# A change to a kernel

A Trainium2 kernel in raw Bass. Each change is traced through the code before it is run; then its result is given, and at the end why.

## The inputs

The reference program's inputs, by name, type and shape:

~~~text
x: float32 [8, 256, 128]
ctx_1024: float32 [8, 256, 128]
mask_BxS2_bf1: bool [8, 256]
L0_xattn_w_q: float32 [128, 128]
L0_xattn_w_k: float32 [128, 128]
L0_xattn_w_v: float32 [128, 128]
L0_xattn_w_o: float32 [128, 128]
L0_ffn_w_gate: int32 [384, 128]
L0_ffn_w_up: int32 [384, 128]
L0_ffn_w_down: int32 [128, 384]
~~~

## The kernel

This version passes the check below. Parts that the changes do not touch are left out, as marked.

~~~python
from contextlib import ExitStack
import concourse.bass as bass
from concourse import mybir
F32 = mybir.dt.float32
BF16 = mybir.dt.bfloat16
I32 = mybir.dt.int32
U8 = mybir.dt.uint8
ALU = mybir.AluOpType
ACT = mybir.ActivationFunctionType
AX = mybir.AxisListType
P = 128
HEADS = 16
DK = 8
PARTS = 3
PRODUCTS = 6
Q_GROUPS = ((2, 1, 3), (1, 4, 2), (0, 1, 1))
K_GROUPS = ((0, 1, 3), (3, 2, 2), (4, 1, 1))
SPREAD = DK * PRODUCTS
MASK_ROW = SPREAD
SHIFT_ROW = MASK_ROW + 1
MAX_ROWS = MASK_ROW + 1
ROWS = SHIFT_ROW + 2
HALF_ROWS = 64
RING = 16
LANES = 4
QUADS = HEADS // LANES
VCOLS = 32
V_RING = 4
WEIGHT_SCALE = 1.0 / 127.0
EPS = 1e-5
ONES_PAIR = 1.0 + 0x3F80 / 2.0**23
def build(nc, x, ctxT, mask, wkq_in, wvo_in, wff_in, out):
    _, B, TT, D = x.shape
    S = TT * P
    HALF = HEADS // 2
    CH = 3
    LAST = B - 1
    SCALE = float(DK) ** -0.5
    with ExitStack() as ctx:
        def sb(name, shape, dt):
            return ctx.enter_context(nc.sbuf_tensor(name, shape, dt))
        def bank(name):
            return ctx.enter_context(nc.psum_tensor(name, [P, 512], F32))
        def sem(name):
            return ctx.enter_context(nc.semaphore(name))
        score_bank = [bank(f"score_bank{i}") for i in range(2)]
        max_bank = [bank(f"max_bank{i}") for i in range(2)]
        pv_bank, post_bank, ffn_bank, prep_bank = (bank(f"{n}_bank") for n in ("pv", "post", "ffn", "prep"))
        k_rows = [nc.dram_tensor(f"k_rows{b}", [SPREAD, HEADS * S], BF16, kind="Internal") for b in range(B)]
        q_rows = [nc.dram_tensor(f"q_rows{b}", [SPREAD, HEADS * S], BF16, kind="Internal") for b in range(B)]
        ident = sb("ident", [P, P], F32)
        ident_bf = sb("ident_bf", [P, P], BF16)
        minus_half = sb("minus_half", [P, B * TT], F32)
        wkq = sb("wkq", [P, 2, D], F32)
        wvo = sb("wvo", [P, 2, D], F32)
        wff_int = sb("wff_int", [P, CH * 3, P], I32)
        wff = sb("wff", [P, CH * 3, P], F32)
        mask_u8 = sb("mask_u8", [B, S], U8)
        mask_f = sb("mask_f", [B, S], F32)
        mask_bias = sb("mask_bias", [B, S], BF16)
        x_all = sb("x_all", [P, B, TT, D], F32)
        ctx_all = sb("ctx_all", [P, B, S], F32)
        x1 = sb("x1", [P, B, TT, D], F32)
        y = sb("y", [P, B, TT, D], F32)
        q_ops = [sb(f"q_ops{i}", [P, HEADS, S], BF16) for i in range(2)]
        k_ops = [sb(f"k_ops{i}", [P, HEADS, S], BF16) for i in range(2)]
        v_ops = [sb(f"v_ops{i}", [P, TT, HEADS // 2, 2, VCOLS], F32) for i in range(V_RING)]
        kq_f = sb("kq_f", [P, 2 * S], F32)
        kq_rest = sb("kq_rest", [P, 2 * S], F32)
        kq_parts = sb("kq_parts", [P, 2, PARTS, 2 * S], BF16)
        stats1 = sb("stats1", [P, B, TT, 6], F32)
        moments1 = sb("moments1", [P, B, TT, 2], F32)
        var1 = sb("var1", [P, B * TT], F32)
        rstd1 = sb("rstd1", [P, B * TT], F32)
        xn1 = sb("xn1", [P, TT, D], F32)
        xn1_t = sb("xn1_t", [P, S], F32)
        stats2 = sb("stats2", [P, TT, 6], F32)
        moments2 = sb("moments2", [P, TT, 2], F32)
        var2 = sb("var2", [P, TT], F32)
        rstd2 = sb("rstd2", [P, TT], F32)
        xn2 = sb("xn2", [P, TT, D], F32)
        xn2_t = sb("xn2_t", [P, S], F32)
        neg_max = sb("neg_max", [P, 2, TT, HEADS], F32)
        max_parts = sb("max_parts", [P, 2, TT, 2, HALF], BF16)
        max_t = [sb(f"max_t{g}", [2 * HALF, S], BF16) for g in range(2)]
        probs = sb("probs", [P, RING, TT, S], F32)
        pv_t = sb("pv_t", [P, 2, S], F32)
        recip = sb("recip", [P, 4 * LANES, 2], F32)
        attn = sb("attn", [P, TT, 2, LANES, 2, DK], F32)
        attn_t = sb("attn_t", [P, S], F32)
        tanh = sb("tanh", [P, 2, S], F32)
        gated = sb("gated", [P, 2, S], F32)
        hidden = sb("hidden", [P, 2, CH, S], F32)
        x_in = [sem(f"x_in{i}") for i in range(3)]
        ctx_in = [sem(f"ctx_in{i}") for i in range(4)]
        wkq_loaded, wvo_loaded, wff_loaded, mask_loaded = (sem(f"{w}_loaded") for w in ("wkq", "wvo", "wff", "mask"))
        k_bounced = [sem(f"k_bounced{b}") for b in range(B)]
        q_bounced = [sem(f"q_bounced{b}") for b in range(B)]
        k_spread = [sem(f"k_spread{b}") for b in range(B)]
        q_spread = [sem(f"q_spread{b}") for b in range(B)]
# ... lines 101 to 106 left out
        v_zero23, v_filled23 = sem("v_zero23"), sem("v_filled23")
# ... lines 108 to 118 left out
        xn1_t_ready, xn2_t_ready, attn_t_ready = sem("xn1_t_ready"), sem("xn2_t_ready"), sem("attn_t_ready")
        v_ready, max_t_ready, tanh_ready = sem("v_ready"), sem("max_t_ready"), sem("tanh_ready")
        max_done = sem("max_done")
        stats1_done, moments1_done, var1_done = sem("stats1_done"), sem("moments1_done"), sem("var1_done")
# ... lines 123 to 133 left out
        def rows(ops, b, n):
            first = HALF_ROWS * (b % 2)
            return ops[(b // 2) % 2][first:first + n]
        def x_wait(eng, b):
            eng.wait_ge(x_in[min(b, 2)], 16)
        def ctx_wait(eng, b):
            eng.wait_ge(ctx_in[(0, 1, 2, 2, 3, 3, 3, 3)[b]], 16)
        def from_dram(eng, b, side):
            dram, ops, wrote, landed = ((q_rows, q_ops, q_bounced, q_spread), (k_rows, k_ops, k_bounced, k_spread))[side]
            eng.wait_ge(wrote[b], 16 * PARTS)
            if b >= 4:
                eng.wait_ge(scores_ready, HEADS * (b - 3))
            eng.dma_start(rows(ops, b, SPREAD).rearrange("r h s -> r (h s)"), dram[b].ap()).then_inc(landed[b], 16)
        def half_from_dram(eng, side, g):
            dram, ops, landed = ((q_rows, q_ops, q_half), (k_rows, k_ops, k_half))[side]
            eng.dma_start(rows(ops, 0, SPREAD)[:, HALF * g:HALF * (g + 1)].rearrange("r h s -> r (h s)"),
                          dram[0].ap()[:, HALF * S * g:HALF * S * (g + 1)]).then_inc(landed[g], 16)
        def spread_mask(eng, b):
            first = HALF_ROWS * (b % 2) + MASK_ROW
            eng.dma_start(k_ops[(b // 2) % 2][first:first + 1],
                          mask_bias[b:b + 1, :].rearrange("o (n s) -> o n s", n=1).broadcast_to([1, HEADS, S]))\
                .then_inc(k_spread[b], 16)
        @block.sync
        def _(sp):
            def to_dram(b, side, part):
                dram, groups, landed = ((q_rows, Q_GROUPS, q_bounced), (k_rows, K_GROUPS, k_bounced))[side]
                first, stride, n = groups[part]
                of = kq_parts[:, b % 2, part, S * (1 - side):S * (2 - side)]
                to = dram[b].ap()
                row = HEADS * S
                sp.dma_start(bass.AP(to.tensor, first * DK * row, [(S, P), (stride * DK * row, n), (1, S)]),
                             bass.AP(of.tensor, of.offset, [of.ap[0], (0, n), of.ap[1]])).then_inc(landed[b], 16)
            def spread_shift(b, g):
                first = HALF_ROWS * (b % 2) + SHIFT_ROW
                sp.wait_ge(max_t_ready, 2 * b + g + 1)
                sp.dma_start(q_ops[(b // 2) % 2][first:first + 2, HALF * g:HALF * (g + 1)], max_t[g][:, :])\
                    .then_inc(shift_spread[b][g], 16)
            def store(b):
                sp.wait_ge(y_done, b + 1)
                sp.dma_start(out[:, b], y[:, b]).then_inc(stored, 16)
# ... lines 174 to 196 left out
            from_dram(sp, 1, 1)
            spread_mask(sp, 1)
            from_dram(sp, 1, 0)
            sp.dma_start(wff_int[:, :, :], wff_in).then_inc(wff_loaded, 16)
            spread_shift(0, 0)
            sp.dma_start(ctx_all[:, 4:B], ctxT[:, 4:B]).then_inc(ctx_in[3], 16)
            for b in range(B):
                spread_shift(b, 1)
                if b + 2 < B:
                    for side in (1, 0):
                        for part, done in enumerate((part1_done, part2_done, part3_done)):
                            sp.wait_ge(done, b + 1)
                            to_dram(b + 2, side, part)
                if b >= 3:
                    store(b - 3)
                if b + 2 < B:
                    if b == 0:
                        sp.wait_ge(k_filled[1], 1)
                        sp.wait_ge(q_filled[1], 1)
                    from_dram(sp, b + 2, 1)
                    spread_mask(sp, b + 2)
                    from_dram(sp, b + 2, 0)
                if b + 1 < B:
                    spread_shift(b + 1, 0)
            for b in range(B - 3, LAST):
                store(b)
            for t in range(TT):
                sp.wait_ge(y_done, B + t)
                sp.dma_start(out[:, LAST, t], y[:, LAST, t]).then_inc(stored, 16)
            sp.wait_ge(stored, 16 * (B + 1))
        @block.tensor
        def _(pe):
            def scores(b, k, t):
                n = HEADS * b + k
                if t == 0:
                    if k % HALF == 0:
                        pe.wait_ge(shift_spread[b][k // HALF], 16)
                    if n >= 2:
                        pe.wait_ge(probs_ready, n - 1)
                mm = pe.matmul(score_bank[k % 2][:, t * S:(t + 1) * S], rows(k_ops, b, ROWS)[:, k, t * P:(t + 1) * P],
                               rows(q_ops, b, ROWS)[:, k, :], start=True, stop=True)
                if t == TT - 1:
                    mm.then_inc(scores_ready, 1)
            def max_scores(b, k, t):
                n = HEADS * b + k
                if t == 0:
                    if b == 0 and k % HALF == 0:
                        pe.wait_ge(k_spread[0], 16)
                        pe.wait_ge(k_half[k // HALF], 16)
                        pe.wait_ge(q_half[k // HALF], 16)
                    elif k == 0:
                        pe.wait_ge(k_spread[b], 32)
                        pe.wait_ge(q_spread[b], 16)
                    if n >= 2:
                        pe.wait_ge(max_done, n - 1)
                mm = pe.matmul(max_bank[k % 2][:, t * S:(t + 1) * S],
                               rows(q_ops, b, MAX_ROWS)[:, k, t * P:(t + 1) * P],
                               rows(k_ops, b, MAX_ROWS)[:, k, :], start=True, stop=True)
                if t == TT - 1:
                    mm.then_inc(max_scores_ready, 1)
            def turn_xn1(b, to):
                pe.wait_ge(xn1_done, b + 1)
                for t in range(TT):
                    mm = pe.transpose(to[:, t * P:(t + 1) * P], xn1[:, t], ident[:, :])
                mm.then_inc(xn1_turned, 1)
            def project_k(b, to):
                ctx_wait(pe, b)
                return pe.matmul(to, wkq[:, 0], ctx_all[:, b], start=True, stop=True)
            def project_q(b, to):
                pe.wait_ge(xn1_t_ready, b + 1)
                return pe.matmul(to, wkq[:, 1], xn1_t[:, :], start=True, stop=True)
            def project_v(b, to):
                for t in range(TT):
                    mm = pe.matmul(to[:, t * P:(t + 1) * P], ctx_all[:, b, t * P:(t + 1) * P], wvo[:, 0],
                                   start=True, stop=True)
                mm.then_inc(v_proj, 1)
            def turn_max(b, g, to):
                pe.wait_ge(max_part2, 2 * b + g + 1)
                turned = to[:, :].bitcast(BF16)
                for t in range(TT):
                    mm = pe.transpose(turned[0:2 * HALF, t * P:(t + 1) * P],
                                      max_parts[:, g, t].rearrange("p i h -> p (i h)"), ident_bf[:, :])
                mm.then_inc(max_turned, 1)
            def times_v(b, quad, to):
                pe.wait_ge(probs_ready, HEADS * b + LANES * (quad + 1))
                if quad == 0:
                    pe.wait_ge(v_ready, b + 1)
                    if b:
                        pe.wait_ge(pv_copied, b)
                g, s = quad // 2, quad % 2
                for t in range(TT):
                    for lane in range(LANES):
                        mm = pe.matmul(to[VCOLS * lane:VCOLS * (lane + 1), g * S:(g + 1) * S],
                                       v_ops[b % V_RING][:, t, LANES * g + lane, s],
                                       probs[:, (LANES * quad + lane) % RING, t],
                                       start=t == 0 and (quad == 0 or (b == LAST and quad == 2)),
                                       stop=t == TT - 1 and (quad == QUADS - 1 or (b == LAST and quad == 1)),
                                       skip_group_check=True)
                mm.then_inc(pv_done, 1)
            def turn_pv(b):
                pe.wait_ge(pv_copied, b + 1)
                if b == 0:
                    pe.wait_ge(max_t_ready, 1)
                else:
                    pe.wait_ge(xn2_t_ready, b)
                for t in range(TT):
                    for g in range(2):
                        n = 2 * t + g
                        mm = pe.transpose(post_bank[:, n * P:(n + 1) * P], pv_t[:, g, t * P:(t + 1) * P], ident[:, :])
                mm.then_inc(pv_turned, 1)
            def turn_pv_half(b, g):
                pe.wait_ge(pv_copied, b + g + 1)
                if g == 0:
                    pe.wait_ge(xn2_t_ready, b)
                else:
                    pe.wait_ge(attn_done, b + 1)
                for t in range(TT):
                    n = 2 * t + g
                    mm = pe.transpose(post_bank[:, n * P:(n + 1) * P], pv_t[:, g, t * P:(t + 1) * P], ident[:, :])
                mm.then_inc(pv_turned, 1)
            def turn_attn(b):
                pe.wait_ge(attn_done, b + (1 if b < LAST else 2))
                for t in range(TT):
                    mm = pe.transpose(post_bank[:, t * P:(t + 1) * P],
                                      attn[:, t].rearrange("p g l s d -> p (g l s d)"), ident[:, :])
                mm.then_inc(attn_turned, 1)
            def project_attn(b):
                pe.wait_ge(attn_t_ready, b + 1)
                for t in range(TT):
                    mm = pe.matmul(post_bank[:, t * P:(t + 1) * P], attn_t[:, t * P:(t + 1) * P], wvo[:, 1],
                                   start=True, stop=True)
                mm.then_inc(attn_proj, 1)
            def turn_xn2(b):
                pe.wait_ge(xn2_done, b + 1)
                for t in range(TT):
                    mm = pe.transpose(post_bank[:, t * P:(t + 1) * P], xn2[:, t], ident[:, :])
                mm.then_inc(xn2_turned, 1)
            def project_gate(b, c, to):
                pe.wait_ge(xn2_t_ready, b + 1)
                return pe.matmul(to[:, 0:S], wff[:, 2 * c], xn2_t[:, :], start=True, stop=True)
            def project_up(b, c, to):
                pe.matmul(to[:, S:2 * S], wff[:, 2 * c + 1], xn2_t[:, :], start=True, stop=True).then_inc(gate_up, 1)
            def project_gate_up(b, c, to):
                project_gate(b, c, to)
                project_up(b, c, to)
            def project_down(b, t, to):
                pe.wait_ge(hidden_done, CH * (b + 1))
                for c in range(CH):
                    mm = pe.matmul(to[:, t * P:(t + 1) * P], hidden[:, b % 2, c, t * P:(t + 1) * P], wff[:, 2 * CH + c],
                                   start=c == 0, stop=c == CH - 1)
                if t == TT - 1:
                    mm.then_inc(down_done, 1)
            def project_down_by_chunk(b, to):
                for c in range(CH):
                    pe.wait_ge(hidden_done, CH * b + c + 1)
                    for t in range(TT):
                        mm = pe.matmul(to[t][:, 0:P], hidden[:, b % 2, c, t * P:(t + 1) * P], wff[:, 2 * CH + c],
                                       start=c == 0, stop=c == CH - 1)
                        if c == CH - 1:
                            mm.then_inc(down_done, 1)
            def both(b, k):
                for n in (k, k + 1):
                    for t in range(TT):
                        scores(b, n, t)
                        if b < LAST:
                            max_scores(b + 1, n, t)
            def keep_warm(n, to):
                for _ in range(n):
                    pe.matmul(to[:, 0:P], ident_bf[:, :], ident_bf[:, :], start=True, stop=True)
            def max_head(b, k):
                for t in range(TT):
                    max_scores(b, k, t)
            pe.wait_ge(ident_ready, 2)
            keep_warm(18, pv_bank)
            pe.wait_ge(wkq_loaded, 16)
            project_k(0, score_bank[0][:, 0:S]).then_inc(k_proj, 1)
            project_k(1, max_bank[0][:, 0:S]).then_inc(k_proj, 1)
            keep_warm(16, pv_bank)
            turn_xn1(0, score_bank[1])
            keep_warm(6, pv_bank)
            project_q(0, ffn_bank[:, 0:S]).then_inc(q_proj, 1)
            pe.wait_ge(wvo_loaded, 16)
            project_v(0, post_bank)
            turn_xn1(1, prep_bank)
            keep_warm(6, pv_bank)
            project_q(1, score_bank[1][:, 0:S]).then_inc(q_proj, 1)
            pe.wait_ge(v_ready, 1)
            project_v(1, post_bank)
            keep_warm(40, pv_bank)
            pe.wait_ge(k_rest, 2)
            for k in range(HEADS):
                max_head(0, k)
                keep_warm(4, pv_bank)
                if k == 3:
                    turn_xn1(2, prep_bank)
                if k == 6:
                    pe.wait_ge(xn1_t_ready, 3)
                    project_k(2, prep_bank[:, 0:S])
                    project_q(2, prep_bank[:, S:2 * S]).then_inc(kq_proj, 1)
                if k == 9:
                    pe.wait_ge(v_ready, 2)
                    turn_max(0, 0, post_bank)
                if k == 11:
                    pe.wait_ge(kq_copied, 1)
                    turn_xn1(3, prep_bank)
                if k == 14:
                    pe.wait_ge(xn1_t_ready, 4)
                    project_k(3, prep_bank[:, 0:S])
                    project_q(3, prep_bank[:, S:2 * S]).then_inc(kq_proj, 1)
            pe.wait_ge(q_rest, 2)
            for b in range(LAST):
                prep = b < B - 4
                both(b, 0)
                if b == 0:
                    keep_warm(8, post_bank)
                if b >= 2:
                    turn_xn2(b - 2)
                if b == 0:
                    pe.wait_ge(kq_copied, 2)
                elif b + 2 < B:
                    pe.wait_ge(v_ready, b + 3)
                else:
                    pe.wait_ge(max_t_ready, 2 * b + 1)
                turn_max(b, 1, prep_bank)
                if b >= 1:
                    times_v(b - 1, 3, pv_bank)
                both(b, 2)
                if b == 0:
                    keep_warm(4, post_bank)
                    pe.wait_ge(max_t_ready, 2)
                    project_v(2, prep_bank)
                elif prep:
                    pe.wait_ge(max_t_ready, 2 * b + 2)
                    turn_xn1(b + 4, prep_bank)
                if b >= 3:
                    project_down(b - 3, 0, ffn_bank)
                    project_down(b - 3, 1, ffn_bank)
                both(b, 4)
                if b == 0:
                    keep_warm(4, post_bank)
                    pe.wait_ge(v_ready, 3)
                    turn_xn1(4, prep_bank)
                if b >= 1:
                    turn_pv(b - 1)
                if b >= 2:
                    if b >= 3:
                        pe.wait_ge(y_done, b - 2)
                    else:
                        pe.wait_ge(wff_ready, 1)
                    project_gate_up(b - 2, 0, ffn_bank)
                both(b, 6)
                if prep:
                    pe.wait_ge(xn1_t_ready, b + 5)
                    project_k(b + 4, prep_bank[:, 0:S])
                    project_q(b + 4, prep_bank[:, S:2 * S]).then_inc(kq_proj, 1)
                if b >= 1:
                    turn_attn(b - 1)
                both(b, 8)
                times_v(b, 0, pv_bank)
                if prep:
                    pe.wait_ge(kq_copied, b + 3)
                else:
                    pe.wait_ge(max_t_ready, 2 * b + 2)
                turn_max(b + 1, 0, prep_bank)
                if b >= 1:
                    project_attn(b - 1)
                both(b, 10)
                if b == 0:
                    keep_warm(8, post_bank)
                if b >= 2:
                    pe.wait_ge(hidden_done, CH * (b - 2) + 1)
                    project_gate_up(b - 2, 1, ffn_bank)
                both(b, 12)
                times_v(b, 1, pv_bank)
                if b + 3 < B:
                    pe.wait_ge(max_t_ready, 2 * b + 3)
                    project_v(b + 3, prep_bank)
                both(b, 14)
                if b >= 2:
                    pe.wait_ge(hidden_done, CH * (b - 2) + 2)
                    project_gate_up(b - 2, 2, ffn_bank)
                times_v(b, 2, pv_bank)
            b = LAST
            both(b, 0)
            turn_xn2(b - 2)
            pe.wait_ge(max_t_ready, 2 * b + 1)
            turn_max(b, 1, prep_bank)
            times_v(b - 1, 3, pv_bank)
            both(b, 2)
            turn_pv(b - 1)
            project_down(b - 3, 0, ffn_bank)
            project_down(b - 3, 1, ffn_bank)
            both(b, 4)
            turn_attn(b - 1)
            pe.wait_ge(max_done, HEADS * B)
            project_gate_up(b - 2, 0, max_bank[0])
            both(b, 6)
            project_attn(b - 1)
            project_gate_up(b - 2, 1, max_bank[1])
            both(b, 8)
            times_v(b, 0, pv_bank)
            pe.wait_ge(y_done, b - 2)
            project_gate_up(b - 2, 2, ffn_bank)
            both(b, 10)
            turn_xn2(b - 1)
            times_v(b, 1, pv_bank)
            both(b, 12)
            times_v(b, 2, prep_bank)
            both(b, 14)
            turn_pv_half(b, 0)
            pe.wait_ge(hidden_done, CH * (b - 2) + 1)
            project_gate_up(b - 1, 0, max_bank[0])
            times_v(b, 3, prep_bank)
            pe.wait_ge(hidden_done, CH * (b - 2) + 2)
            project_gate_up(b - 1, 1, max_bank[1])
            turn_pv_half(b, 1)
            pe.wait_ge(hidden_done, CH * (b - 2) + 3)
            project_gate_up(b - 1, 2, ffn_bank)
            turn_attn(b)
            project_down(b - 2, 0, pv_bank)
            project_attn(b)
            project_down(b - 2, 1, pv_bank)
            project_down(b - 1, 0, prep_bank)
            turn_xn2(b)
            project_down(b - 1, 1, prep_bank)
            pe.wait_ge(probs_ready, HEADS * B)
            project_gate(b, 0, score_bank[0]).then_inc(gate_last, 1)
            project_up(b, 0, score_bank[1])
            project_gate(b, 1, max_bank[0]).then_inc(gate_last, 1)
            project_up(b, 1, max_bank[1])
            project_gate(b, 2, ffn_bank).then_inc(gate_last, 1)
            project_up(b, 2, post_bank)
            pe.wait_ge(y_done, b - 1)
            project_down_by_chunk(b, (pv_bank, score_bank[0]))
        @block.scalar
        def _(act):
            def exp(b, k):
                n = HEADS * b + k
                if k % LANES == 0 and n >= RING:
                    act.wait_ge(pv_done, n // LANES - RING // LANES + 1)
                act.wait_ge(scores_ready, n + 1)
                act.activation(probs[:, k % RING].rearrange("p t s -> p (t s)"), score_bank[k % 2][:, :], ACT.Exp,
                               scale=SCALE).then_inc(probs_ready, 1)
            def copy_max_t(b, g, of):
                act.wait_ge(max_turned, 2 * b + g + 1)
                if b:
                    act.wait_ge(shift_spread[b - 1][g], 16)
                act.activation(max_t[g][:, :], of[:, :].bitcast(BF16)[0:2 * HALF, 0:S], ACT.Copy)\
                    .then_inc(max_t_ready, 1)
            def copy_pv(b):
                act.wait_ge(pv_done, QUADS * (b + 1))
                if b:
                    act.wait_ge(pv_turned, b)
                act.activation(pv_t[:, :, :].rearrange("p g s -> p (g s)"), pv_bank[:, :], ACT.Copy)\
                    .then_inc(pv_copied, 1)
            def copy_pv_half(b, g, of):
                act.wait_ge(pv_done, QUADS * b + 2 * (g + 1))
                act.wait_ge(pv_turned, b)
                act.activation(pv_t[:, g], of[:, g * S:(g + 1) * S], ACT.Copy).then_inc(pv_copied, 1)
            def copy_attn_t(b):
                act.wait_ge(attn_turned, b + 1)
                if b:
                    act.wait_ge(attn_proj, b)
                act.activation(attn_t[:, :], post_bank[:, 0:S], ACT.Copy).then_inc(attn_t_ready, 1)
            def copy_xn1_t(b, of):
                act.wait_ge(xn1_turned, b + 1)
                if b:
                    if b <= 2:
                        act.wait_ge(q_proj, b)
                    else:
                        act.wait_ge(kq_proj, b - 2)
                act.activation(xn1_t[:, :], of[:, 0:S], ACT.Copy).then_inc(xn1_t_ready, 1)
            def copy_xn2_t(b):
                act.wait_ge(xn2_turned, b + 1)
                if b:
                    act.wait_ge(gate_up, CH * b)
                act.activation(xn2_t[:, :], post_bank[:, 0:S], ACT.Copy).then_inc(xn2_t_ready, 1)
            def copy_kq(b):
                act.wait_ge(kq_proj, b - 1)
                if b > 2:
                    act.wait_ge(rest_done, b - 2)
                act.activation(kq_f[:, :], prep_bank[:, :], ACT.Copy).then_inc(kq_copied, 1)
            def part1(b, part, proj, of, lo, done):
                act.wait_ge(proj, b + 1)
                act.activation(kq_parts[:, b, part, lo:lo + S], of, ACT.Copy).then_inc(done, 1)
            def place_v(b, of):
                act.wait_ge(v_proj, b + 1)
                if b < 2:
                    act.wait_ge(v_filled, b + 1)
                elif b < V_RING:
                    act.wait_ge(v_filled23, b - 1)
                else:
                    act.wait_ge(pv_done, QUADS * (b - V_RING + 1))
                to = v_ops[b % V_RING][:, :, :, :, :]
                act.activation(bass.AP(to.tensor, to.offset, [to.ap[0], (2 * VCOLS, TT * HEADS // 2), (VCOLS + DK, 2),
                                                              (1, DK)]),
                               of[:, 0:TT * D].rearrange("p (n s d) -> p n s d", s=2, d=DK), ACT.Copy)\
                    .then_inc(v_ready, 1)
            def fill_v(i):
                to = v_ops[i][:, :, :, :, :]
                act.activation(to.rearrange("p t n s c -> p (t n s c)"),
                               ident[:, 0:1].broadcast_to([P, TT * HEADS * VCOLS]), ACT.Copy, scale=0.0)\
                    .then_inc(v_zero23, 1)
                act.wait_ge(v_zero23, i - 1)
                act.activation(bass.AP(to.tensor, to.offset + 2 * DK, [to.ap[0], (2 * VCOLS, TT * HEADS // 2),
                                                                       (VCOLS + 1, 2)]),
                               ident[:, 0:1].rearrange("p (a b) -> p a b", a=1).broadcast_to([P, TT * HEADS // 2, 2]),
                               ACT.Copy, bias=1.0, scale=0.0).then_inc(v_filled23, 1)
            def gate_tanh(b, c, of):
                n = CH * b + c
                act.wait_ge(gate_up, n + 1)
                if n >= 2:
                    act.wait_ge(gated_done, n - 1)
                act.activation(tanh[:, n % 2], of[:, 0:S], ACT.Tanh, scale=0.5 * WEIGHT_SCALE).then_inc(tanh_ready, 1)
            def last_gate_tanh(c, of):
                n = CH * LAST + c
                act.wait_ge(gate_last, c + 1)
                act.wait_ge(gated_done, n - 1)
                act.activation(tanh[:, n % 2], of[:, 0:S], ACT.Tanh, scale=0.5 * WEIGHT_SCALE).then_inc(tanh_ready, 1)
            act.dma_start(wkq[:, :, :], wkq_in).then_inc(wkq_loaded, 16)
            act.dma_start(wvo[:, :, :], wvo_in).then_inc(wvo_loaded, 16)
            act.dma_start(mask_u8[:, :], mask).then_inc(mask_loaded, 16)
            act.wait_ge(ident_ready, 1)
            act.activation(tanh[:, 0, 0:1], ident[:, 0:1], ACT.Exp).then_inc(table_loaded, 1)
            act.activation(k_ops[1][:, :, :].rearrange("p h s -> p (h s)").bitcast(F32),
                           ident[:, 0:1].broadcast_to([P, HEADS * S // 2]), ACT.Copy, bias=ONES_PAIR, scale=0.0)\
                .then_inc(k_filled[1], 1)
            part1(0, 0, k_proj, score_bank[0][:, 0:S], 0, k_part1)
            part1(0, 1, k_rest, kq_rest[:, 0:S], 0, k_part2)
            part1(1, 0, k_proj, max_bank[0][:, 0:S], 0, k_part1)
            copy_xn1_t(0, score_bank[1])
            part1(0, 0, q_proj, ffn_bank[:, 0:S], S, q_part1)
            part1(1, 1, k_rest, kq_f[:, 0:S], 0, k_part2)
            part1(0, 1, q_rest, kq_rest[:, S:2 * S], S, q_part2)
            act.wait_ge(mask_ready, 1)
            act.wait_ge(k_filled[0], 1)
            spread_mask(act, 0)
            act.wait_ge(k_bounced[0], 16 * PARTS)
            for g in range(2):
                half_from_dram(act, 1, g)
            place_v(0, post_bank)
            copy_xn1_t(1, prep_bank)
            part1(1, 0, q_proj, score_bank[1][:, 0:S], S, q_part1)
            part1(1, 1, q_rest, kq_f[:, S:2 * S], S, q_part2)
            place_v(1, post_bank)
            fill_v(2)
            fill_v(3)
            copy_xn1_t(2, prep_bank)
            copy_kq(2)
            copy_max_t(0, 0, post_bank)
            copy_xn1_t(3, prep_bank)
            act.wait_ge(wff_loaded, 16)
            act.activation(wff[:, :, :], wff_int[:, :, :], ACT.Copy).then_inc(wff_ready, 1)
            copy_kq(3)
            for b in range(LAST):
                exp(b, 0)
                exp(b, 1)
                if b >= 2:
                    copy_xn2_t(b - 2)
                copy_max_t(b, 1, prep_bank)
                exp(b, 2)
                exp(b, 3)
                if b >= 1:
                    copy_pv(b - 1)
                else:
                    place_v(2, prep_bank)
                exp(b, 4)
                exp(b, 5)
                if b < B - 4:
                    copy_xn1_t(b + 4, prep_bank)
                if b >= 2:
                    gate_tanh(b - 2, 0, ffn_bank)
                exp(b, 6)
                exp(b, 7)
                if b < B - 4:
                    copy_kq(b + 4)
                if b >= 1:
                    copy_attn_t(b - 1)
                exp(b, 8)
                exp(b, 9)
                copy_max_t(b + 1, 0, prep_bank)
                exp(b, 10)
                exp(b, 11)
                if b >= 2:
                    gate_tanh(b - 2, 1, ffn_bank)
                exp(b, 12)
                exp(b, 13)
                if b + 3 < B:
                    place_v(b + 3, prep_bank)
                exp(b, 14)
                exp(b, 15)
                if b >= 2:
                    gate_tanh(b - 2, 2, ffn_bank)
            b = LAST
            exp(b, 0)
            exp(b, 1)
            copy_xn2_t(b - 2)
            copy_max_t(b, 1, prep_bank)
            copy_pv(b - 1)
            for k in range(2, 6):
                exp(b, k)
            copy_attn_t(b - 1)
            gate_tanh(b - 2, 0, max_bank[0])
            exp(b, 6)
            exp(b, 7)
            gate_tanh(b - 2, 1, max_bank[1])
            exp(b, 8)
            exp(b, 9)
            gate_tanh(b - 2, 2, ffn_bank)
            exp(b, 10)
            exp(b, 11)
            copy_xn2_t(b - 1)
            exp(b, 12)
            exp(b, 13)
            copy_pv_half(b, 0, pv_bank)
            exp(b, 14)
            exp(b, 15)
            gate_tanh(b - 1, 0, max_bank[0])
            copy_pv_half(b, 1, prep_bank)
            gate_tanh(b - 1, 1, max_bank[1])
            copy_attn_t(b)
            gate_tanh(b - 1, 2, ffn_bank)
            copy_xn2_t(b)
            last_gate_tanh(0, score_bank[0])
            last_gate_tanh(1, max_bank[0])
            last_gate_tanh(2, ffn_bank)
        @block.vector
        def _(dve):
            def head_max(b, k):
                dve.wait_ge(max_scores_ready, HEADS * b + k + 1)
                dve.tensor_reduce(neg_max[:, b % 2, :, k], max_bank[k % 2][:, :].rearrange("p (t s) -> p t s", t=TT),
                                  AX.X, ALU.max, negate=True).then_inc(max_done, 1)
            def parts_of_max(b, g):
                of = neg_max[:, b % 2, :, HALF * g:HALF * (g + 1)]
                dve.wait_ge(max_done, HEADS * b + HALF * (g + 1))
                dve.tensor_copy(max_parts[:, g, :, 0], of).then_inc(max_part1, 1)
                dve.wait_ge(max_part1, 2 * b + g + 1)
                dve.tensor_tensor(max_parts[:, g, :, 1], of, max_parts[:, g, :, 0], ALU.subtract)\
                    .then_inc(max_part2, 1)
            def stats_of_x(b):
                x_wait(dve, b)
                for t in range(TT):
                    ins = dve.bn_stats(stats1[:, b, t], x_all[:, b, t])
                ins.then_inc(stats1_done, 1)
            def moments_of_x(b):
                dve.wait_ge(stats1_done, b + 1)
                for t in range(TT):
                    ins = dve.bn_aggr(moments1[:, b, t], stats1[:, b, t])
                ins.then_inc(moments1_done, 1)
            def eps_of_x(b):
                dve.wait_ge(moments1_done, b + 1)
                dve.tensor_scalar(var1[:, TT * b:TT * (b + 1)], moments1[:, b, :, 1], EPS, None, ALU.add)\
                    .then_inc(var1_done, 1)
            def normalise_x(b):
                dve.wait_ge(rstd1_done, b + 1)
                if b:
                    dve.wait_ge(xn1_turned, b)
                for t in range(TT):
                    n = TT * b + t
                    ins = dve.tensor_scalar(xn1[:, t], x_all[:, b, t], moments1[:, b, t, 0:1], rstd1[:, n:n + 1],
                                            ALU.subtract, ALU.mult)
                ins.then_inc(xn1_done, 1)
            def rest(b, part1, of, to, lo, done):
                dve.wait_ge(part1, b + 1)
                dve.tensor_tensor(to[:, lo:lo + S], of, kq_parts[:, b, 0, lo:lo + S], ALU.subtract).then_inc(done, 1)
            def part3(part2, lo, done):
                dve.wait_ge(part2, 1)
                dve.tensor_tensor(kq_parts[:, 0, 2, lo:lo + S], kq_rest[:, lo:lo + S], kq_parts[:, 0, 1, lo:lo + S],
                                  ALU.subtract).then_inc(done, 1)
            def reciprocals(b):
                dve.wait_ge(pv_turned, b + 1)
                turned = post_bank[:, :].rearrange("p (n c) -> p n c", c=VCOLS)
                dve.reciprocal(recip[:, :, :], turned[:, :, 2 * DK:2 * DK + 2]).then_inc(recip_done, 1)
            def normalise(b):
                dve.wait_ge(recip_done, b + 1)
                turned = post_bank[:, :].rearrange("p (n c) -> p n c", c=VCOLS)
                n = 2 * TT * LANES
                dve.tensor_tensor(attn[:, :, :, :, :, :].rearrange("p t g l s d -> p (t g l) s d"),
                                  turned[:, :, 0:2 * DK].rearrange("p n (s d) -> p n s d", s=2),
                                  recip[:, :, :].rearrange("p n (s o) -> p n s o", o=1).broadcast_to([P, n, 2, DK]),
                                  ALU.mult).then_inc(attn_done, 1)
            def reciprocals_of_half(b, g):
                dve.wait_ge(pv_turned, b + g + 1)
                turned = post_bank[:, :].rearrange("p (t g l c) -> p t g l c", t=TT, g=2, l=LANES)
                dve.reciprocal(recip[:, :, :].rearrange("p (t g l) s -> p t g l s", t=TT, g=2)[:, :, g],
                               turned[:, :, g, :, 2 * DK:2 * DK + 2]).then_inc(recip_done, 1)
            def normalise_half(b, g):
                dve.wait_ge(recip_done, b + g + 1)
                turned = post_bank[:, :].rearrange("p (t g l c) -> p t g l c", t=TT, g=2, l=LANES)
                scale = recip[:, :, :].rearrange("p (t g l) (s o) -> p t g l s o", t=TT, g=2, o=1)
                for t in range(TT):
                    ins = dve.tensor_tensor(attn[:, t, g], turned[:, t, g, :, 0:2 * DK].rearrange("p l (s d) -> p l s d", s=2),
                                            scale[:, t, g].broadcast_to([P, LANES, 2, DK]), ALU.mult)
                ins.then_inc(attn_done, 1)
            def residual(b):
                dve.wait_ge(attn_proj, b + 1)
                dve.tensor_tensor(x1[:, b], post_bank[:, 0:TT * D].rearrange("p (t d) -> p t d", t=TT), x_all[:, b],
                                  ALU.add).then_inc(x1_done, 1)
            def stats_of_x1(b):
                dve.wait_ge(x1_done, b + 1)
                for t in range(TT):
                    ins = dve.bn_stats(stats2[:, t], x1[:, b, t])
                ins.then_inc(stats2_done, 1)
            def moments_of_x1(b):
                dve.wait_ge(stats2_done, b + 1)
                if b:
                    dve.wait_ge(xn2_done, b)
                for t in range(TT):
                    ins = dve.bn_aggr(moments2[:, t], stats2[:, t])
                ins.then_inc(moments2_done, 1)
            def eps_of_x1(b):
                dve.wait_ge(moments2_done, b + 1)
                dve.tensor_scalar(var2[:, :], moments2[:, :, 1], EPS, None, ALU.add).then_inc(var2_done, 1)
            def hide(b, c, of):
                n = CH * b + c
                dve.wait_ge(tanh_ready, n + 1)
                dve.scalar_tensor_tensor(out=gated[:, n % 2], in0=tanh[:, n % 2], scalar=1.0, in1=of[:, 0:S],
                                         op0=ALU.add, op1=ALU.mult).then_inc(gated_done, 1)
                dve.wait_ge(gated_done, n + 1)
                dve.tensor_tensor(hidden[:, b % 2, c], of[:, S:2 * S], gated[:, n % 2], ALU.mult).then_inc(hidden_done, 1)
            def hide_last(c, gate, up):
                n = CH * LAST + c
                dve.wait_ge(tanh_ready, n + 1)
                dve.scalar_tensor_tensor(out=gated[:, n % 2], in0=tanh[:, n % 2], scalar=1.0, in1=gate[:, 0:S],
                                         op0=ALU.add, op1=ALU.mult).then_inc(gated_done, 1)
                dve.wait_ge(gated_done, n + 1)
                dve.wait_ge(gate_up, n + 1)
                dve.tensor_tensor(hidden[:, LAST % 2, c], up[:, S:2 * S], gated[:, n % 2], ALU.mult)\
                    .then_inc(hidden_done, 1)
            def output(b, of):
                dve.wait_ge(down_done, b + 1)
                dve.scalar_tensor_tensor(out=y[:, b], in0=of[:, 0:TT * D].rearrange("p (t d) -> p t d", t=TT),
                                         scalar=0.5 * WEIGHT_SCALE**3, in1=x1[:, b], op0=ALU.mult, op1=ALU.add)\
                    .then_inc(y_done, 1)
            def normalise_x1(b):
                dve.wait_ge(rstd2_done, b + 1)
                dve.wait_ge(xn2_turned, b)
                for t in range(TT):
                    ins = dve.tensor_scalar(xn2[:, t], x1[:, b, t], moments2[:, t, 0:1], rstd2[:, t:t + 1],
                                            ALU.subtract, ALU.mult)
                ins.then_inc(xn2_done, 1)
            def fill_q(i):
                dve.memset(q_ops[i][:, :, :].rearrange("p h s -> p (h s)").bitcast(F32), ONES_PAIR)\
                    .then_inc(q_filled[i], 1)
# ... lines 841 to 854 left out
            normalise_x(1)
            rest(0, q_part1, ffn_bank[:, 0:S], kq_rest, S, q_rest)
            dve.wait_ge(mask_sub, 1)
            dve.tensor_scalar(mask_bias[:, :], mask_f[:, :], 1e3, None, ALU.mult).then_inc(mask_ready, 1)
# ... lines 859 to 874 left out
            for b in range(LAST):
                head_max(b + 1, 0)
                head_max(b + 1, 1)
                if b >= 3:
                    hide(b - 3, 2, ffn_bank)
                head_max(b + 1, 2)
                head_max(b + 1, 3)
                if b >= 3:
                    output(b - 3, ffn_bank)
                else:
                    stats_of_x(b + 5)
# ... lines 886 to 894 left out
                if b >= 2:
                    hide(b - 2, 0, ffn_bank)
                head_max(b + 1, 8)
                head_max(b + 1, 9)
# ... lines 899 to 908 left out
                if b >= 2:
                    hide(b - 2, 1, ffn_bank)
                head_max(b + 1, 14)
                head_max(b + 1, 15)
            b = LAST
            hide(b - 3, 2, ffn_bank)
            reciprocals(b - 1)
            normalise(b - 1)
            output(b - 3, ffn_bank)
            hide(b - 2, 0, max_bank[0])
            residual(b - 1)
# ... lines 920 to 923 left out
            normalise_x1(b - 1)
            hide(b - 2, 2, ffn_bank)
            reciprocals_of_half(b, 0)
            normalise_half(b, 0)
# ... lines 928 to 934 left out
            eps_of_x1(b)
            hide(b - 1, 2, ffn_bank)
            normalise_x1(b)
            output(b - 2, pv_bank)
            output(b - 1, prep_bank)
            hide_last(0, score_bank[0], score_bank[1])
            hide_last(1, max_bank[0], max_bank[1])
            hide_last(2, ffn_bank, post_bank)
            for t in range(TT):
                dve.wait_ge(down_done, B + t)
# ... lines 945 to 948 left out
        def _(pool):
            def root_of_x(b):
                pool.wait_ge(var1_done, b + 1)
                pool.tensor_tensor(rstd1[:, TT * b:TT * (b + 1)], var1[:, TT * b:TT * (b + 1)],
                                   minus_half[:, TT * b:TT * (b + 1)], ALU.pow).then_inc(rstd1_done, 1)
            def normalise_x(b):
                pool.wait_ge(rstd1_done, b + 1)
                pool.wait_ge(xn1_turned, b)
                for t in range(TT):
                    n = TT * b + t
                    ins = pool.tensor_scalar(xn1[:, t], x_all[:, b, t], moments1[:, b, t, 0:1], rstd1[:, n:n + 1],
                                             ALU.subtract, ALU.mult)
                ins.then_inc(xn1_done, 1)
            def part3_of_1(part2, lo, done):
                pool.wait_ge(part2, 2)
                pool.tensor_tensor(kq_parts[:, 1, 2, lo:lo + S], kq_f[:, lo:lo + S], kq_parts[:, 1, 1, lo:lo + S],
                                   ALU.subtract).then_inc(done, 1)
            def split_kq(b):
                pool.wait_ge(kq_copied, b - 1)
                pool.wait_ge(k_bounced[b - 2], 16 * PARTS)
                pool.wait_ge(q_bounced[b - 2], 16 * PARTS)
                pool.tensor_copy(kq_parts[:, b % 2, 0], kq_f[:, :]).then_inc(part1_done, 1)
                pool.wait_ge(part1_done, b - 1)
                pool.tensor_tensor(kq_rest[:, :], kq_f[:, :], kq_parts[:, b % 2, 0], ALU.subtract)\
                    .then_inc(rest_done, 1)
                pool.wait_ge(rest_done, b - 1)
                pool.tensor_copy(kq_parts[:, b % 2, 1], kq_rest[:, :]).then_inc(part2_done, 1)
            def part3_kq(b):
                pool.wait_ge(part2_done, b - 1)
                pool.tensor_tensor(kq_parts[:, b % 2, 2], kq_rest[:, :], kq_parts[:, b % 2, 1], ALU.subtract)\
                    .then_inc(part3_done, 1)
            def parts_of_max(b, g):
                of = neg_max[:, b % 2, :, HALF * g:HALF * (g + 1)]
                pool.wait_ge(max_done, HEADS * b + HALF * (g + 1))
                pool.tensor_copy(max_parts[:, g, :, 0], of).then_inc(max_part1, 1)
                pool.wait_ge(max_part1, 2 * b + g + 1)
                pool.tensor_tensor(max_parts[:, g, :, 1], of, max_parts[:, g, :, 0], ALU.subtract)\
                    .then_inc(max_part2, 1)
            def root_of_x1(b):
                pool.wait_ge(var2_done, b + 1)
                pool.tensor_tensor(rstd2[:, :], var2[:, :], minus_half[:, 0:TT], ALU.pow).then_inc(rstd2_done, 1)
            def normalise_x1(b):
                pool.wait_ge(rstd2_done, b + 1)
                if b:
                    pool.wait_ge(xn2_turned, b)
                for t in range(TT):
                    ins = pool.tensor_scalar(xn2[:, t], x1[:, b, t], moments2[:, t, 0:1], rstd2[:, t:t + 1],
                                             ALU.subtract, ALU.mult)
                ins.then_inc(xn2_done, 1)
            def fill_v(i):
                to = v_ops[i][:, :, :, :, :]
                pool.memset(to, 0.0).then_inc(v_zero, 1)
                pool.wait_ge(v_zero, i + 1)
                pool.memset(bass.AP(to.tensor, to.offset + 2 * DK, [to.ap[0], (2 * VCOLS, TT * HEADS // 2),
                                                                    (VCOLS + 1, 2)]), 1.0).then_inc(v_filled, 1)
# ... lines 1004 to 1012 left out
            pool.wait_ge(consts_ready, 1)
            fill_v(0)
            fill_v(1)
            root_of_x(0)
            root_of_x(1)
# ... lines 1018 to 1027 left out
            for b in range(LAST):
                if b == 0:
                    split_kq(3)
                    part3_kq(3)
                elif b < B - 4:
                    normalise_x(b + 4)
                parts_of_max(b + 1, 0)
# ... lines 1035 to 1045 left out
INPUTS = ("x", "ctxT", "mask", "w_kq", "w_vo", "w_ff")
def kernel(x, ctx_1024, mask_BxS2_bf1, L0_xattn_w_q, L0_xattn_w_k, L0_xattn_w_v, L0_xattn_w_o, L0_ffn_w_gate,
# ... lines 1048 to 1051 left out
    def by_place(w):
        w = np.asarray(w)
        return w.reshape(HEADS, DK, w.shape[1]).transpose(2, 1, 0).reshape(w.shape[1], HEADS * DK)
    def by_lane(w):
        w = np.asarray(w)
        return w.reshape(-1, 2, 2, LANES, DK).transpose(0, 1, 3, 2, 4).reshape(w.shape)
# ... lines 1058 to 1073 left out
    aps = [nc.dram_tensor(name, arrays[name].shape, mybir.dt.from_np(arrays[name].dtype), kind="ExternalInput").ap()
           for name in INPUTS]
    out = nc.dram_tensor("out", by_row.shape, F32, kind="ExternalOutput").ap()
# ... lines 1077 to 1080 left out
~~~

## The check

Each version is built for the chip and then run in the instruction-level simulator with its race detector on. The run must end, and the outputs must be finite and agree with the reference within bounds. A version can fail by a data race, a semaphore race, a deadlock, NaN or inf, wrong values, a read of memory that it has not written, or a refusal by the build. The simulator fills memory that was never written with NaN and refuses most reads of bytes that still belong to an earlier tile. The race detector takes semaphore waits and drains, with what follows from them, as order. Queue order serves between TensorE's matmuls and transposes, except in the row-tile case below; on another engine it does not order a compute instruction's write after an earlier compute instruction's read, whatever the distance. It also counts as data races, when nothing orders them, two engines on one PSUM bank and 32-partition quadrant, reads included; two matmuls from different row tiles of one tiling mode into one bank and quadrant; and two Pool instructions in which different Q7 cores both read or both write the same 16 partitions, the cores being counted from each operand's start partition. A wait on an engine's compute instruction covers its earlier compute instructions. Most reads of SBUF or PSUM bytes last written under another tensor's name are refused, padding included.

## Change 1, to the kernel above

~~~diff
--- before.py
+++ after.py
@@ -25,7 +25,7 @@
 LANES = 4
 QUADS = HEADS // LANES
 VCOLS = 32
-V_RING = 4
+V_RING = 8
 WEIGHT_SCALE = 1.0 / 127.0
 EPS = 1e-5
 ONES_PAIR = 1.0 + 0x3F80 / 2.0**23
@@ -266,6 +266,7 @@
                 pe.wait_ge(xn1_t_ready, b + 1)
                 return pe.matmul(to, wkq[:, 1], xn1_t[:, :], start=True, stop=True)
             def project_v(b, to):
+                ctx_wait(pe, b)
                 for t in range(TT):
                     mm = pe.matmul(to[:, t * P:(t + 1) * P], ctx_all[:, b, t * P:(t + 1) * P], wvo[:, 0],
                                    start=True, stop=True)
@@ -393,9 +394,15 @@
                     pe.wait_ge(xn1_t_ready, 3)
                     project_k(2, prep_bank[:, 0:S])
                     project_q(2, prep_bank[:, S:2 * S]).then_inc(kq_proj, 1)
+                if k == 5:
+                    pe.wait_ge(v_ready, 2)
+                    project_v(2, post_bank)
                 if k == 9:
-                    pe.wait_ge(v_ready, 2)
+                    pe.wait_ge(v_ready, 3)
                     turn_max(0, 0, post_bank)
+                if k == 13:
+                    pe.wait_ge(max_t_ready, 1)
+                    project_v(3, post_bank)
                 if k == 11:
                     pe.wait_ge(kq_copied, 1)
                     turn_xn1(3, prep_bank)
@@ -413,8 +420,8 @@
                     turn_xn2(b - 2)
                 if b == 0:
                     pe.wait_ge(kq_copied, 2)
-                elif b + 2 < B:
-                    pe.wait_ge(v_ready, b + 3)
+                elif b <= 2:
+                    pe.wait_ge(v_ready, 2 * b + 4)
                 else:
                     pe.wait_ge(max_t_ready, 2 * b + 1)
                 turn_max(b, 1, prep_bank)
@@ -424,7 +431,7 @@
                 if b == 0:
                     keep_warm(4, post_bank)
                     pe.wait_ge(max_t_ready, 2)
-                    project_v(2, prep_bank)
+                    project_v(4, prep_bank)
                 elif prep:
                     pe.wait_ge(max_t_ready, 2 * b + 2)
                     turn_xn1(b + 4, prep_bank)
@@ -434,7 +441,7 @@
                 both(b, 4)
                 if b == 0:
                     keep_warm(4, post_bank)
-                    pe.wait_ge(v_ready, 3)
+                    pe.wait_ge(v_ready, 5)
                     turn_xn1(4, prep_bank)
                 if b >= 1:
                     turn_pv(b - 1)
@@ -461,16 +468,17 @@
                 if b >= 1:
                     project_attn(b - 1)
                 both(b, 10)
-                if b == 0:
-                    keep_warm(8, post_bank)
+                if b < 2:
+                    pe.wait_ge(max_t_ready, 2 * b + 3)
+                    project_v(b + 5, prep_bank)
                 if b >= 2:
                     pe.wait_ge(hidden_done, CH * (b - 2) + 1)
                     project_gate_up(b - 2, 1, ffn_bank)
                 both(b, 12)
                 times_v(b, 1, pv_bank)
-                if b + 3 < B:
-                    pe.wait_ge(max_t_ready, 2 * b + 3)
-                    project_v(b + 3, prep_bank)
+                if b == 1:
+                    pe.wait_ge(v_ready, 7)
+                    project_v(7, prep_bank)
                 both(b, 14)
                 if b >= 2:
                     pe.wait_ge(hidden_done, CH * (b - 2) + 2)
@@ -642,12 +650,18 @@
             fill_v(2)
             fill_v(3)
             copy_xn1_t(2, prep_bank)
+            place_v(2, post_bank)
             copy_kq(2)
+            fill_v(4)
             copy_max_t(0, 0, post_bank)
             copy_xn1_t(3, prep_bank)
+            fill_v(5)
+            place_v(3, post_bank)
             act.wait_ge(wff_loaded, 16)
             act.activation(wff[:, :, :], wff_int[:, :, :], ACT.Copy).then_inc(wff_ready, 1)
             copy_kq(3)
+            fill_v(6)
+            fill_v(7)
             for b in range(LAST):
                 exp(b, 0)
                 exp(b, 1)
@@ -659,7 +673,7 @@
                 if b >= 1:
                     copy_pv(b - 1)
                 else:
-                    place_v(2, prep_bank)
+                    place_v(4, prep_bank)
                 exp(b, 4)
                 exp(b, 5)
                 if b < B - 4:
@@ -677,12 +691,14 @@
                 copy_max_t(b + 1, 0, prep_bank)
                 exp(b, 10)
                 exp(b, 11)
+                if b < 2:
+                    place_v(b + 5, prep_bank)
                 if b >= 2:
                     gate_tanh(b - 2, 1, ffn_bank)
                 exp(b, 12)
                 exp(b, 13)
-                if b + 3 < B:
-                    place_v(b + 3, prep_bank)
+                if b == 1:
+                    place_v(7, prep_bank)
                 exp(b, 14)
                 exp(b, 15)
                 if b >= 2:
~~~

### Trace

1. Hunks in order.
 - `V_RING = 8`: `v_ops` becomes 8 tiles, indexed `b % 8`.
 - `project_v` gains `ctx_wait(pe, b)` on `ctx_in`.
 - PE max loop: `project_v(2, post_bank)` at k=5; the wait before `turn_max(0, 0, post_bank)` becomes `v_ready` 3; `project_v(3, post_bank)` at k=13 after `max_t_ready` 1.
 - PE batch loop: the `v_ready` wait before `turn_max(b, 1, prep_bank)` becomes `2 * b + 4` for b = 1, 2.
 - PE b=0: `project_v(4, prep_bank)` replaces `project_v(2, prep_bank)`, and the next wait is `v_ready` 5.
 - PE after `both(b, 10)`: the b=0 `keep_warm(8, post_bank)` goes; `project_v(b + 5, prep_bank)` comes for b = 0, 1. After `both(b, 12)`, b=1 does `project_v(7, prep_bank)`.
 - ACT: `place_v(2, post_bank)`, `fill_v(4)`, `fill_v(5)`, `place_v(3, post_bank)`, `fill_v(6)`, `fill_v(7)` in the prologue; `place_v(4)`, `place_v(5)`, `place_v(6)`, `place_v(7)` from `prep_bank` in the loop.

2. Space. With TT=2, D=128, S=256, B=8 (eight entries in the `ctx_in` tuple), one `v_ops` tile takes 2·8·2·32·4 = 4096 bytes per partition, so growth is 16 KiB. The large tensors are `q_ops` and `k_ops` 32 KiB together, `probs` 32 KiB, `v_ops` now 32 KiB, `x_all`, `ctx_all`, `x1`, `y` 32 KiB together, and the rest about 44 KiB. The total is near 172 KiB, against about 208 KiB usable as the SBUF page of the Trainium skill states. It fits.

3. Fill counts. `fill_v(i)` does `.then_inc(v_zero23, 1)` and then `act.wait_ge(v_zero23, i - 1)`. For i=2..7 the counts are 1..6 and the waits 1..6. `v_filled23` likewise reaches 1..6. `place_v(b)` takes `elif b < V_RING: act.wait_ge(v_filled23, b - 1)`: b=2 waits 1, b=7 waits 6. Each fill precedes its place in ACT order, and the zero pass is ordered before the ones pass and the V columns by those waits. Each tile is filled once and placed once, so no reuse wait is needed and the `pv_done` branch is dead.

4. Does the prologue deadlock? PE at k=5 waits `v_ready` 2, which `place_v(1, post_bank)` gives before ACT reaches `copy_xn1_t(2)`. PE at k=9 waits `v_ready` 3. ACT's `place_v(2)` follows `copy_xn1_t(2)`, fed by the k=3 transpose, and waits `v_proj` 3 from k=5. `copy_kq(2)` needs `kq_proj` 1 from k=6. `copy_max_t(0, 0)` needs `max_turned` 1 from k=9, giving `max_t_ready` 1 for k=13. `copy_xn1_t(3)` needs the k=11 transpose, which waits `kq_copied` 1, already given. `place_v(3)` needs `v_proj` 4 from k=13. The chain moves forward.

5. `post_bank` in the prologue. `project_v(2)` overwrites after `v_ready` 2, so the read by `place_v(1)` is done. `turn_max(0, 0)` overwrites after `v_ready` 3, so `place_v(2)` is done. `project_v(3)` overwrites after `max_t_ready` 1, so `copy_max_t(0, 0)` is done. Open: who overwrites `post_bank` after `project_v(3)`, and does that writer wait for `v_ready` 4?

6. After k=13 the PE order is: `max_head(0, 14)`, the k=14 block with `xn1_t_ready` 4, `max_head(0, 15)`, `pe.wait_ge(q_rest, 2)`, `both(0, 0)`, then the unchanged `if b == 0: keep_warm(8, post_bank)`. That call writes `post_bank[:, 0:P]` on all 128 partitions. `place_v(3, post_bank)` reads `of[:, 0:TT * D]`, columns 0..255, of the same bank. The next PE wait, `pe.wait_ge(kq_copied, 2)`, stands after that `keep_warm`.

7. Do the waits before it imply ACT's `place_v(3)`?
 - `xn1_t_ready` 4 is posted by `copy_xn1_t(3)`, which comes before `fill_v(5)` and `place_v(3)` on ACT.
 - `q_rest` 2 comes from DVE on batch 1 data, fed by ACT's early `part1` calls.
 - In `both(0, 0)`, n is 0 and 1, so `if n >= 2: pe.wait_ge(probs_ready, n - 1)` does not fire.
 - `shift_spread[0][0]` depends on `max_t_ready` 1, again earlier on ACT.
 - `max_scores(1, 0)` and `max_scores(1, 1)` wait `k_spread[1]` 32, `q_spread[1]` 16 and `max_done` 15 and 16. The spreads come from batch 1's bounces, whose ACT parts precede `place_v(0)` or `place_v(1)`. `max_done` up to 16 is DVE's reduction of batch 0.

 ACT signals posted at or after `place_v(3)` include `v_ready` 4, `wff_ready`, `kq_copied` 2, later `v_filled23`, `max_t_ready` 2 and `probs_ready`. None feeds any printed wait on this path. Some prologue lines of DVE, Pool and SP are left out; the printed chains give them no reason to take these signals before batch 0's maxima.

8. Was this ordered before the change? Then the last user of `post_bank` before `keep_warm(8, post_bank)` was `turn_max(0, 0)`, read by `copy_max_t(0, 0)`, and `shift_spread[0][0]` in `both(0, 0)` covered that read. The new `project_v(3, post_bank)` puts a later reader after it, and the cover does not extend to that. So the PE write and the ACT read of one bank are unordered. The PSUM page says TensorE writing against a ScalarE read on one bank and quadrant is a collision; the later write would also replace V columns of head data not yet copied.

9. Other `keep_warm` calls on `post_bank` at b=0: those after `both(0, 2)` and `both(0, 4)` follow `kq_copied` 2, which ACT posts after `place_v(3)`. They are covered.

10. Loop uses of `prep_bank`. At b=0, `project_v(4)` follows `max_t_ready` 2, and `turn_xn1(4)` follows `v_ready` 5. `project_v(5)` follows `max_t_ready` 3, and b=1's `turn_max(1, 1)` waits `v_ready` 6. At b=1, `project_v(6)` follows `max_t_ready` 5, `project_v(7)` follows `v_ready` 7, and b=2's `turn_max` waits `v_ready` 8. ACT places in the same sequence: 5 after head 11 of b=0, 6 after head 11 and 7 after head 13 of b=1. No cycle and no uncovered overwrite here.

11. `ctx_wait` for b=4..7 names `ctx_in[3]`, loaded by SP right after `spread_shift(0, 0)`, which needs only `max_t_ready` 1. No cycle. `times_v` waits `v_ready` b+1, which posts in order.

12. Weighing: space, counts, progress and `prep_bank` order hold. One access stands open: `keep_warm(8, post_bank)` after `both(0, 0)` against `place_v(3, post_bank)`. The lack of order is the same on every schedule, and a race detector that follows waits should report it before any output is compared. The forecast is a data race on `post_bank`.

Verdict before the run: it fails with a data race (chance of passing: 5 in 100).

### Result

The version failed with a data race.

~~~text
PsumBankConflict: PSUM bank conflict (core 0): PE WRITE(post_bank) and the earlier Activation READ(post_bank) both use PSUM bank 5, partitions 0-31, and nothing orders them: the earlier instruction is Activation instruction #34 and engine PE is only synchronized with Activation instructions through #31.
Prior Instruction I-2044 : ACT Activation wait:S[v_filled23]>=2 out=[dt.float32@v_ops3_set:[[1024, 128], [64, 16], [40, 2], [1, 8]]] in=[dt.float32@post_bank_set:[[512, 128], [1, 256]], 0, 1, 0] func=ActivationFunctionType.Copy  update:S[v_ready]++1
Current Instruction I-529 :  PE Matmult out=[dt.float32@post_bank_set:[[512, 128], [1, 128]]] in=[dt.bfloat16@ident_bf_set:[[128, 128], [1, 128]], dt.bfloat16@ident_bf_set:[[128, 128], [1, 128]]] start_tensor_calc=True stop_tensor_calc=True tile_size=(128, 128) tile_position=(0, 0) 
~~~

## Trying a fix

Steps 6 to 8 found this: `keep_warm(8, post_bank)` is PE's write I-529, `place_v(3, post_bank)` is Activation's read #34 on bank 5, and PE is synchronized with Activation only through #31. PE must wait for `v_ready` 4 directly before that call; the later calls are covered.

~~~diff
--- before.py
+++ after.py
@@ -416,4 +416,5 @@
                 both(b, 0)
                 if b == 0:
+                    pe.wait_ge(v_ready, 4)
                     keep_warm(8, post_bank)
                 if b >= 2:
~~~

The fourth `v_ready` increment comes from `place_v(3)`, so the wait orders its `post_bank` read before the write. ACT reaches that place needing only `v_proj` 4 from k=13 and earlier signals, and nothing that PE issues after the new wait, so no cycle appears. The `prep_bank` hand-overs recount correctly, with `v_ready` 5, 6, 7 and 8. The remaining risk is a fault hidden later in the loop or in left-out lines, which looks small. Chance of passing: 92 in 100.

The patched version passed the check.

The run confirms that the one wait closes the fault and that no other fault was hidden behind it in the simulator; the patched version was not run on a chip. The patch cures the fault: `v_ready` 4 is the increment of the very read at risk, so no more order is added than that bank needs. It gives up the overlap of the eight dummy matmuls with ACT's work up to `place_v(3, post_bank)`. The printed code shows no second place to mend.

## Why change 1 failed

The deciding rule is the check's: two engines on one PSUM bank and quadrant must be ordered. The PSUM page of the Trainium skill says the same of the chip: the collision raises an error and readers mostly get wrong data. A late read would also find overwritten V columns. A chip is exposed whenever the two accesses overlap or the write comes first. Before the change, `shift_spread[0][0]`, which follows `max_t_ready` 1, covered the last reader.

The trace in hindsight. The forecast was right, by the right cause. Steps 6 to 8 decided it, and they hold: the unchanged `keep_warm` after `both(0, 0)`, the list of waits before it, and what `shift_spread[0][0]` had covered.

Step 7 rested partly on left-out prologue lines of DVE, Pool and SP and said so; the message settles that doubt. The pass of the patched version settles for the check the progress, space and `prep_bank` order of steps 2 to 4 and 10.

To carry over. When a change gives a PSUM bank a new last reader on another engine, list the later accesses to that bank and quadrant by other engines, dummy warm-up matmuls included, and check that a wait before each, on it or earlier on its engine, follows from that reader's own increment or that of a later compute instruction or drain on its engine.
